# A change to a kernel

A Trainium2 kernel in raw Bass. Each change is traced through the code before it is run; then its result is given, and at the end why.

## The inputs

From the reference program:

~~~python
kernel_name = 'mk_flamingo_gated_d1_seqx_r8_6d6b5d'
~~~

The reference program's inputs, by name, type and shape:

~~~text
x: float32 [4, 256, 256]
ctx_1024: float32 [4, 256, 128]
g_xattn: float32 [1]
g_ffn: float32 [1]
L0_xattn_Wq: float32 [128, 128]
L0_xattn_bq: float32 [128]
L0_xattn_Wk: float32 [128, 128]
L0_xattn_bk: float32 [128]
L0_ffn_rw1: float32 [256, 128]
L0_ffn_rw2: float32 [128, 8]
L0_ffn_w1: float32 [8, 256, 1024]
L0_ffn_b1: float32 [8, 1024]
L0_ffn_w2: float32 [8, 1024, 256]
L0_ffn_b2: float32 [8, 256]
~~~

## The kernel

This version passes the check below. Parts that the changes do not touch are left out, as marked.

~~~python
import concourse.bass as bass
from concourse import mybir
from contextlib import ExitStack
P = 128
B, L, D = 4, 256, 256
C = 128
TOK = B * L
T = TOK // P
N_EXP, HID, TOPK = 8, 1024, 2
DC = D // P
HC = HID // P
RH = 128
EPS = 1e-5
BLOCKS = (TOPK * TOK + N_EXP + N_EXP * (P - 1)) // P
# ... lines 15 to 41 left out
def flamingo_moe_kernel(nc, x, x_turned, ctx_turned, first, rw1, rw2, w1, b1_turned, w2, b2, consts, out):
# ... lines 43 to 47 left out
    with ctx:
# ... lines 49 to 95 left out
        b1T = sb("b1T", [P, HC * N_EXP], F32)
# ... lines 97 to 137 left out
        eb = sb("eb", [P, BLOCKS], I32)
# ... lines 139 to 169 left out
        h_hi = cf[:, :, :].rearrange("p t n -> p (t n)").bitcast(F16).rearrange(
            "p (u c n) -> p u c n", u=2, c=HC)
        h_lo = lnT[:, :, :, :].rearrange("p a b n -> p (a b n)").bitcast(BF16).rearrange(
            "p (u c n) -> p u c n", u=2, c=HC)
# ... lines 174 to 223 left out
        w1_fetched = [sem("w1_fetched0"), sem("w1_fetched1")]
# ... lines 225 to 228 left out
        tr_x, xT_ready, h_done, gelu_done, h_ready, y_done, y_ready = [
            sem(n) for n in ("tr_x", "xT_ready", "h_done", "gelu_done", "h_ready", "y_done", "y_ready")]
# ... lines 231 to 256 left out
        JN = BLOCKS // 2
        LEAST = (TOPK * TOK + N_EXP + P - 1) // P
        LEAST_LAST, LEAST_ODD = (LEAST - 1) // 2, LEAST // 2
        def count(engine, col, least, most):
            return engine.value_load(used_i[0:1, col:col + 1], min_val=0, max_val=most - least) + least
        def last_pair(engine):
            return count(engine, 0, LEAST_LAST, JN - 1)
        def odd_blocks(engine):
            return count(engine, 1, LEAST_ODD, JN)
# ... lines 266 to 269 left out
        NS = N_EXP
        JS = NS // 2
        def static(i):
            return isinstance(i, int) and i < NS
# ... lines 274 to 293 left out
        def _(sp):
# ... lines 295 to 327 left out
            def fetch_w1(j, u):
                e = sp.value_load(eb[0:1, bass.ds(2 * j + u, 1)], min_val=0, max_val=N_EXP - 1)
                if not isinstance(j, int) or j > JS:
                    sp.wait_ge(h_done, 4 * j + 2 * u - 2)
                for h in range(2):
                    sp.dma_start(w1f[:, u, h, :].bitcast(I32).unsqueeze(1),
                                 w1_words[h][:, bass.ds(e, 1), 0:QW]).then_inc(w1_fetched[u], 16)
            sp.wait_ge(eb_ready, 1)
            wait_weights(sp, QUARTERS - 3)
            fetch_w1(JS, 0)
            fetch_w1(JS, 1)
            sp.wait_ge(used_ready, 1)
            jl, odd = last_pair(sp), odd_blocks(sp)
            for u in range(2):
                fetch_w1(JS + 1, u)
# ... lines 343 to 345 left out
            for u in range(2):
                fetch_w1(JS + 2, u)
            for i in range(JS, NS):
# ... lines 349 to 352 left out
            with sp.Fori(JS + 3, JN - 1) as j:
                with sp.If(j < jl):
# ... lines 355 to 357 left out
            with sp.If(jl < odd):
# ... lines 359 to 373 left out
        def _(pool):
# ... lines 375 to 396 left out
            def gather(i, u):
# ... lines 398 to 400 left out
                else:
                    nc.gpsimd.tensor_copy(gcol[:, s:s + 1], gidx[:, bass.ds(i, 1)]).then_inc(gcol_ready, 1)
                    wait(gcol_ready, i - NS + 1)
                    hold(NS + 2 + u)
                    rows = gcol[:, s:s + 1]
                nc.gpsimd.indirect_dma_start(
                    out=xg[:, s, :], out_offset=None, in_=x_table,
                    in_offset=bass.IndirectOffsetOnAxis(ap=rows, axis=0)).then_inc(gathered[s], 16)
# ... lines 409 to 412 left out
            def put(i, u):
# ... lines 414 to 416 left out
                else:
                    nc.gpsimd.tensor_copy(ycol[:, u:u + 1], yidx[:, bass.ds(i, 1)]).then_inc(ycol_ready, 1)
                    wait(ycol_ready, i - NS + 1)
                    rows = ycol[:, u:u + 1]
                wait(y_ready, i + 1)
                hold(i if static(i) else NS + u)
                nc.gpsimd.indirect_dma_start(
                    out=y_table, out_offset=bass.IndirectOffsetOnAxis(ap=rows, axis=0),
# ... lines 425 to 450 left out
            refill(NS, 0, 4, 32)
            refill(NS + 1, 1, 5, 32)
# ... lines 453 to 455 left out
            def pair(j):
                for u in range(2):
                    refill(2 * j + 2 + u, u, 2 * j + u, 16 * (j - 1))
                    put(2 * j - 2 + u, u)
            pool.wait_ge(used_ready, 1)
            jl, odd, used = last_pair(pool), odd_blocks(pool), used_blocks(pool)
            pair(JS)
            nc.gpsimd.memset(zeros, 0.0).then_inc(zeros_ready, 1)
            for u, b in ((0, 2 * jl), (1, 2 * odd - 1)):
                nc.gpsimd.tensor_copy(last_row[:, u:u + 1], yidx[:, bass.ds(b, 1)]).then_inc(row_ready, 1)
            pair(JS + 1)
            pair(JS + 2)
            wait(zeros_ready, 1)
            wait(row_ready, 2)
            for u in range(2):
                nc.gpsimd.indirect_dma_start(
                    out=y_table, out_offset=bass.IndirectOffsetOnAxis(ap=last_row[:, u:u + 1], axis=0),
                    in_=zeros, in_offset=None, bounds_check=ROWS_Y - 1, oob_is_err=False).then_inc(zeros_sent, 16)
            pair(JS + 3)
            wait(weights_sent, 16)
            wait(place_ready, 1)
            for u in range(2):
                nc.gpsimd.indirect_dma_start(
                    out=w_slot[:, u:u + 1], out_offset=None, in_=w_table,
                    in_offset=bass.IndirectOffsetOnAxis(ap=last_i[:, 0, u:u + 1], axis=0)).then_inc(in_w_slot, 16)
            with pool.Fori(JS + 4, JN - 1) as j:
                with pool.If(j < jl):
                    pair(j)
            put(2 * jl - 2, 0)
            with pool.If(2 * jl + 1 < used):
# ... lines 486 to 491 left out
        def _(act):
# ... lines 493 to 590 left out
            def gelu_half(i, u, e, half):
                act.wait_ge(h_done, 2 * i + half + 1)
                for c in range(4):
                    cc = 4 * half + c
                    bias = b1T[:, e * HC + cc:e * HC + cc + 1] if isinstance(e, int) else b1T[:, bass.ds(e * HC + cc, 1)]
# ... lines 596 to 607 left out
            for i in range(NS):
# ... lines 609 to 619 left out
            def gelus(i, u, aside_of_half=None):
                e = act.value_load(eb[0:1, bass.ds(i, 1)], min_val=0, max_val=N_EXP - 1)
# ... lines 622 to 626 left out
            with act.Fori(JS, JN - 1) as j:
                with act.If(j < jl):
# ... lines 629 to 641 left out
            with act.If(used < 2 * jl + 2):
# ... lines 643 to 654 left out
        def _(dve):
# ... lines 656 to 865 left out
            def experts_of_blocks(spare):
# ... lines 867 to 875 left out
                nc.vector.tensor_scalar(eb[:, :], found, float(N_EXP - 1), None, ALU.min).then_inc(eb_ready, 1)
            def used_counts(spare):
# ... lines 878 to 880 left out
                used = ((0, P + LEAST_LAST * 2 * P, 2 * P), (1, LEAST_ODD * 2 * P, 2 * P), (2, LEAST * P, P))
# ... lines 882 to 898 left out
            def xT_copy(i, u):
# ... lines 900 to 902 left out
                nc.vector.tensor_copy(xT[:, u, :].bitcast(I32),
                                      bank[2 + u][:, 0:D].bitcast(I32)).then_inc(xT_ready, 1)
            def hidden_of(u, half):
                return bank[(0 if u == 0 else 6) + half][:, :].rearrange("p (c n) -> p c n", n=P)
            def hidden_low(i, u, half):
                cs = slice(4 * half, 4 * half + 4)
                dve.wait_ge(hh_ready, 2 * i + half + 1)
                nc.vector.tensor_tensor(out=h_lo[:, u, cs, :], in0=hidden_of(u, half), in1=h_hi[:, u, cs, :],
                                        op=ALU.subtract).then_inc(h_ready, 1)
# ... lines 912 to 967 left out
            def places_of_weights():
                for u, b in ((0, 2 * loaded["last_pair"]), (1, 2 * loaded["odd_blocks"] - 1)):
                    step(nc.vector.tensor_copy(last_f[:, u:u + 1], yidx[:, bass.ds(b, 1)]))
# ... lines 971 to 977 left out
            def owners(u, b):
                step(nc.vector.tensor_copy(last_token[:, u:u + 1], gidx[:, bass.ds(b, 1)]))
# ... lines 980 to 994 left out
            ahead = {0: (15,), 1: (18,), 2: (19,), 3: (22,), 4: (25,), 5: (26,), 6: (30,)}
            behind = {0: (17,), 2: (21,), 3: (24,), 5: (28, 29), 6: (31,)}
            for i in range(NS - 1):
                u = i % 2
                for q in ahead[i]:
# ... lines 1000 to 1015 left out
            def pair(j, between=(), behind=()):
                i = 2 * j
                hidden_low(i - 1, 1, 1)
                xT_copy(i + 1, 1)
                hidden_low(i, 0, 0)
                y_copy(i - 1, 1)
                for work in between:
                    work()
                hidden_low(i, 0, 1)
                xT_copy(i + 2, 0)
                hidden_low(i + 1, 1, 0)
                y_copy(i, 0)
                for work in behind:
                    work()
# ... lines 1030 to 1037 left out
            pair(JS, (weights_of_choices, load_last_pair), (load_odd_blocks,))
            jl, odd = loaded["last_pair"], loaded["odd_blocks"]
            pair(JS + 1, (lambda: constant_weights(0), lambda: constant_weights(1)), (constant_sum, places_of_weights))
            pair(JS + 2, (cat_parts,), (lambda: owners(0, 2 * jl), load_used_blocks))
            used = loaded["used_blocks"]
            pair(JS + 3, (lambda: owners(1, 2 * odd - 1),), (constant_parts, constant_choice))
            with dve.Fori(JS + 4, JN - 1) as j:
                with dve.If(j < jl):
                    pair(j)
# ... lines 1047 to 1071 left out
            with dve.If(used < 2 * jl + 2):
# ... lines 1073 to 1089 left out
        def _(pe):
# ... lines 1091 to 1136 left out
                pe.wait_ge(x2_ready, 2 * b + 2)
                if b == 0:
                    pe.wait_ge(in_router, 32)
                for c in range(DC):
                    last = mm(bank[3 + b][:, 0:L], rw1_s[:, c, :], xnT[:, b % 2, c, :], start=(c == 0), stop=(c == DC - 1))
                last.then_inc(rh_done, 1)
            def router_logits(b):
                pe.wait_ge(rh_ready, b + 1)
                for j in range(2):
                    t = 2 * b + j
                    last = mm(bank[1][:, t * N_EXP:(t + 1) * N_EXP], rh[:, b % 3, P * j:P * j + P], rw2_s[:, :],
                              start=True, stop=True)
                last.then_inc(logits, 1)
            project(0)
            energies(0)
            energies(1)
            project(1)
            energies(2)
            probT_tr(0)
            energies(3)
            mix(0)
            probT_tr(1)
            probT_tr(2)
            mix(1)
            probT_tr(3)
            mix(2)
            pe.wait_ge(in_cst, 16)
            xnT_tr(0)
            mix(3)
            router_hidden(0)
            xnT_tr(1)
            keep_busy(4, 1, filler)
            router_hidden(1)
            keep_busy(4, 1, filler)
            xnT_tr(2)
            xnT_tr(3)
            router_logits(0)
            router_hidden(2)
            router_logits(1)
            router_hidden(3)
            router_logits(2)
            mm(tokens_p, ident, tokp1[:, 0, :], start=True, stop=True)
            router_logits(3)
            pe.wait_ge(small_ready, 1)
            keep_busy(12, 0, filler)
            pe.wait_ge(choice_ready, 1)
            n = T * N_EXP
            m2 = M16[:, :, :].rearrange("p t e -> p (t e)")
            mm(bank[4][:, 0:n], upper16[:, :], m2[:, (T - 1) * N_EXP:(2 * T - 1) * N_EXP], start=True, stop=False)
            for s in range(1, T):
                mm(bank[4][:, 0:n], ones16[:, :], m2[:, (T - 1 - s) * N_EXP:(2 * T - 1 - s) * N_EXP],
                   start=False, stop=(s == T - 1))
            mm(bank[4][:, P:P + n], ones16[:, :], m2[:, (T - 1) * N_EXP:(2 * T - 1) * N_EXP],
               start=True, stop=True).then_inc(counted, 1)
            pe.wait_ge(choice_ready, 2)
            mm(bank[5][:, 0:P], ones16[:, :], E16[:, :, :, :].rearrange("p k t e -> p (k t e)"), start=True, stop=True)
            keep_busy(8, 0, filler)
            pe.wait_ge(onehot_ready, 1)
            mm(bank[0][:, 0:N_EXP], col0[:, :], dumb[:, :], start=True, stop=False)
            for kt in range(TOPK * T):
                if kt % 4 == 0:
                    pe.wait_ge(onehot_ready, kt // 4 + 1)
                    keep_busy(1, 1, filler)
                last = mm(bank[0][:, 0:N_EXP], ohr[:, kt, :], oh_first[:, kt // T, kt % T, :], start=False,
                          stop=(kt == TOPK * T - 1))
            last.then_inc(codes_done, 1)
            keep_busy(14, 1, filler)
            def rest_of_codes():
                pe.wait_ge(rest_ready, 1)
                for kt in range(TOPK * T):
                    last = mm(bank[4][:, D:D + REST], ohr[:, kt, :], oh_rest[:, kt, :], start=(kt == 0),
                              stop=(kt == TOPK * T - 1))
                last.then_inc(codes_done, 1)
            def tokens_tr(i, u):
                s = xg_slot(i, u)
                pe.wait_ge(*tokens_in(i, u))
                for c in range(2 * DC):
                    if c < DC:
                        last = tr(bank[2 + u][:, :].bitcast(F16)[:, P * c:P * c + P], xg[:, s, P * c:P * c + P], ident16[:, :])
                    else:
# ... lines 1217 to 1231 stand in the diff
                cs = slice(c * P, (c + 1) * P)
                for d in range(DC):
                    if e is None:
                        wh, wl = w1f_hi[u][:, d, cs], w1f_lo[u][:, d, cs]
                    else:
                        wh, wl = w1_hi[:, e, d, cs], w1_lo[:, e, d, cs]
                    mm(o, wh, xh[:, d, :], start=(d == 0), stop=False)
                    mm(o, wh, xl[:, d, :], start=False, stop=False)
# ... lines 1240 to 1315 stand in the diff
                mm(bank[OUT_BANK[q]][:, D:2 * D], catT[:, P * t + P:P * t + 2 * P], cb_split, start=False, stop=False)
            def owned_by(u, final):
                pe.wait_ge(high_y[u], 1)
                pe.wait_ge(low_y[u], 1)
                for t in range(T):
                    o = bank[OUT_BANK[t // 2]][:, (t % 2) * D:(t % 2 + 1) * D]
                    mm(o, owner[:, u, t, :], yw_hi[u], start=False, stop=False)
                    last = mm(o, owner[:, u, t, :], yw_lo[u], start=False, stop=(final and t % 2 == 1))
                    if final and t % 2:
                        last.then_inc(all_added, 1)
            def first_constants():
                pe.wait_ge(cb_ready, 2)
                pe.wait_ge(catT_ready, 2)
                constants_of(0)
# ... lines 1330 to 1337 stand in the diff
                owned_by(1, False)
# ... lines 1339 to 1350 stand in the diff
                owned_by(0, False)
                owned_by(1, True)
def shape_constants():
    import numpy as np
    c = np.zeros((P, C_ALL), np.float32)
    p = np.arange(P)
    c[:, C_ID:C_ID + P] = np.eye(P)
    c[:, C_UP:C_UP + P] = p[:, None] <= p[None, :]
    c[:, C_IOTA:C_IOTA + P] = p[None, :]
    e = np.arange(N_EXP)
    c[:, C_DESC:C_DESC + N_EXP] = N_EXP - e
    lt = np.zeros((N_EXP, N_EXP + 1), np.float32)
    lt[:, :N_EXP] = P * (e[None, :] < e[:, None])
    lt[:, N_EXP] = P * (N_EXP - 1)
    c[:, C_LT:C_LT + N_EXP * (N_EXP + 1)] = lt.reshape(-1)
    c[:, C_THR:C_THR + N_EXP] = P * (1 + e)
    c[:, C_BLK:C_BLK + BLOCKS] = P * np.arange(BLOCKS)
    t = np.arange(T)
    token = 1 + L * (t // 2)[None, :] + 2 * p[:, None] + (t % 2)[None, :]
    c[:, C_TOK:C_TOK + TOPK * T] = np.concatenate([token, -token], axis=1)
    c[e, C_DUM + e] = ZERO_TOKEN + e
    c[:, C_END:C_END + N_EXP] = P
    c[:, C_TILE:C_TILE + T] = -(1 + L * (t // 2) + t % 2)[None, :]
    for g, part in enumerate(PARTS_B):
        c[CAT * g:CAT * (g + 1), C_PART + part] = 1
    return c
def kernel(**inputs):
    import numpy as _np
    import concourse.bacc as _bacc
    from concourse import mybir as _mybir
    from concourse.bass_utils import run_bass_kernel_spmd as _run
    nc = _bacc.Bacc("TRN2", target_bir_lowering=False, num_devices=1)
    given = {name: _np.asarray(a) for name, a in inputs.items()}
    x = given["x"]
    laid_out = {
        "x": x,
        "x_turned": x.reshape(B, P, 2, DC, P).transpose(4, 0, 3, 2, 1).reshape(P, B * L * DC),
        "ctx_turned": given["ctx_1024"].reshape(TOK, C).T,
        "first": _np.concatenate(
            [given["L0_xattn_Wq"].T, given["L0_xattn_Wk"].T, given["L0_xattn_bq"][:, None], given["L0_xattn_bk"][:, None],
             _np.broadcast_to(given["g_xattn"], (P, 1)), _np.broadcast_to(given["g_ffn"], (P, 1))], axis=1),
        "rw1": given["L0_ffn_rw1"],
        "rw2": given["L0_ffn_rw2"],
        "w1": given["L0_ffn_w1"],
        "b1_turned": given["L0_ffn_b1"].reshape(N_EXP * HC, P).T,
        "w2": given["L0_ffn_w2"],
        "b2": given["L0_ffn_b2"],
    }
    arrays, args = {}, []
    for name, a in laid_out.items():
        a = _np.ascontiguousarray(a)
        arrays[f"in_{name}"] = a
        args.append(nc.dram_tensor(f"in_{name}", a.shape, _mybir.dt.from_np(a.dtype), kind="ExternalInput").ap())
    a = shape_constants()
    arrays["in_consts"] = a
    args.append(nc.dram_tensor("in_consts", a.shape, _mybir.dt.from_np(a.dtype), kind="ExternalInput").ap())
    args.append(nc.dram_tensor("out_0", (B, L, D), _mybir.dt.float32, kind="ExternalOutput").ap())
    flamingo_moe_kernel(nc, *args)
    r = _run(nc, [arrays], core_ids=[0])
    return r.results[0]["out_0"]
~~~

## The check

Each version is built for the chip and then run in the instruction-level simulator with its race detector on. The run must end, and the outputs must be finite and agree with the reference within bounds. A version can fail by a data race, a semaphore race, a deadlock, NaN or inf, wrong values, a read of memory that it has not written, or a refusal by the build. The simulator fills memory that was never written with NaN and refuses most reads of bytes that still belong to an earlier tile. The race detector takes semaphore waits and drains, with what follows from them, as order. Queue order serves between TensorE's matmuls and transposes, except in the row-tile case below; on another engine it does not order a compute instruction's write after an earlier compute instruction's read, whatever the distance. It also counts as data races, when nothing orders them, two engines on one PSUM bank and 32-partition quadrant, reads included; two matmuls from different row tiles of one tiling mode into one bank and quadrant; and two Pool instructions in which different Q7 cores both read or both write the same 16 partitions, the cores being counted from each operand's start partition. A wait on an engine's compute instruction covers its earlier compute instructions. Most reads of SBUF or PSUM bytes last written under another tensor's name are refused, padding included.

## Change 1, to the kernel above

~~~diff
--- before.py
+++ after.py
@@ -1217,15 +1217,15 @@
                         last = tr(bank[2 + u][:, :].bitcast(BF16)[:, P * c:P * c + P],
                                   xg[:, s, P * c:P * c + P].bitcast(BF16), identb[:, :])
                 last.then_inc(tr_x, 1)
-            experts = [pe.alloc_register(f"expert_{n}") for n in ("before", "even")]
-            def load_experts(j):
-                for k, r in enumerate(experts):
-                    pe.load(r, eb[0:1, bass.ds(2 * j - 1 + k, 1)])
-            def up(i, u, e, c):
+            def load_experts():
+                ahead = [pe.alloc_register(f"expert_{n}") for n in range(NS, 2 * (JN - 1))]
+                last = [pe.alloc_register(f"expert_{n}") for n in ("before_last", "last_even", "last_odd")]
+                pe.load(ahead, eb[0:1, NS:2 * (JN - 1)])
+                pe.load(last, eb[0:1, bass.ds(2 * jl - 1, 3)])
+                return [[pe.snap(r, min_val=0, max_val=N_EXP - 1) for r in rs] for rs in (ahead, last)]
+            def up(i, u, e, c, x_count):
                 if c == 0:
-                    pe.wait_ge(xT_ready, i + 1)
-                    if e is None:
-                        pe.wait_ge(w1_fetched[u], 16 * (i - u) - 32 * (JS - 1))
+                    pe.wait_ge(xT_ready, x_count)
                 xh = xT[:, u, 0:D].rearrange("p (d n) -> p d n", d=DC)
                 xl = xT[:, u, D:2 * D].bitcast(BF16).rearrange("p (d n) -> p d n", d=DC)
                 o = bank[(0 if u == 0 else 6) + c // 4][:, (c % 4) * P:(c % 4 + 1) * P]
@@ -1240,76 +1240,83 @@
                     last = mm(o, wl, xh[:, d, :], start=False, stop=(d == DC - 1))
                 if c % 4 == 3:
                     last.then_inc(h_done, 1)
-            def down(i, u, e, c):
-                if c % 4 == 0:
-                    pe.wait_ge(h_ready, 2 * i + c // 4 + 1)
+            def down(u, e, c, w1_next=None):
                 o = bank[4 + u][:, 0:D]
                 ex = e if isinstance(e, int) else bass.ds(e, 1)
                 mm(o, h_hi[:, u, c, :], w2_hi[:, ex, 1, c, :], start=(c == 0), stop=False)
                 mm(o, h_hi[:, u, c, :], w2_lo[:, ex, 1, c, :], start=False, stop=False)
+                if w1_next is not None:
+                    pe.wait_ge(w1_fetched[1 - u], w1_next)
                 last = mm(o, h_lo[:, u, c, :], w2_hi[:, ex, 1, c, :], start=False, stop=(c == HC - 1))
                 if c == HC - 1:
                     last.then_inc(y_done, 1)
-            def ups(i, u, e, half):
+            def ups(i, u, e, half, x_count, h_count=None):
                 for c in range(4 * half, 4 * half + 4):
-                    up(i, u, e, c)
-            def downs(i, u, e, half):
+                    if h_count is not None and c % 4 == 3:
+                        pe.wait_ge(h_ready, h_count)
+                    up(i, u, e, c, x_count)
+            def downs(u, e, half, w1_next=None):
                 for c in range(4 * half, 4 * half + 4):
-                    down(i, u, e, c)
+                    down(u, e, c, w1_next if c == HC - 1 else None)
+            def w1_count(j):
+                return 32 * j - 32 * (JS - 1)
             tokens_tr(0, 0)
             for i in range(NS):
                 u = i % 2
                 wait_weights(pe, QPE * i + 1)
                 for half in range(2):
-                    ups(i, u, i, half)
+                    ups(i, u, i, half, i + 1, 2 * i - 1 + half if i else None)
                     if half == 0:
                         if i == 0:
                             pe.wait_ge(elg_ready, 1)
                         tokens_tr(i + 1, 1 - u)
                     if i:
                         wait_weights(pe, QPE * i - 2 + half)
-                        downs(i - 1, 1 - u, i - 1, half)
+                        downs(1 - u, i - 1, half, w1_count(JS) if i == NS - 1 else None)
                     if i == 4 and half == 0:
                         pe.wait_ge(y_ready, 3)
                         rest_of_codes()
                     if i == NS - 1 and half == 0:
                         pe.wait_ge(eb_ready, 1)
-                        pe.reg_mov(experts[0], NS - 1)
-                        pe.load(experts[1], eb[0:1, 2 * JS:2 * JS + 1])
                         pe.wait_ge(used_ready, 1)
                         jl = last_pair(pe)
                         used = used_blocks(pe)
-            def first_half(j, between=None):
-                ea, eb_ = [pe.snap(r, min_val=0, max_val=N_EXP - 1) for r in experts]
-                for half in range(2):
-                    ups(2 * j, 0, None, half)
-                    if half == 0:
-                        tokens_tr(2 * j + 1, 1)
-                    downs(2 * j - 1, 1, ea, half)
-                    if half == 0 and between:
-                        between()
-                return eb_
+                        expert_of, last_experts = load_experts()
+            def half_block(i, u, e, half, x_count, h_count, w1_next, between=None):
+                ups(i, u, None, half, x_count, h_count)
+                if half == 0:
+                    tokens_tr(i + 1, 1 - u)
+                downs(1 - u, e, half, w1_next)
+                if between:
+                    between()
             def pair(j):
-                i = 2 * j
-                eb_ = first_half(j)
-                load_experts(j + 1)
-                for half in range(2):
-                    ups(i + 1, 1, None, half)
-                    if half == 0:
-                        tokens_tr(i + 2, 0)
-                    downs(i, 0, eb_, half)
+                ea, eb_ = [NS - 1 if 2 * j + k < NS else expert_of[2 * j + k - NS] for k in (-1, 0)]
+                half_block(2 * j, 0, ea, 0, 2 * j + 1, 4 * j - 1, None)
+                half_block(2 * j, 0, ea, 1, 2 * j + 1, 4 * j, w1_count(j))
+                half_block(2 * j + 1, 1, eb_, 0, 2 * j + 2, 4 * j + 1, None)
+                half_block(2 * j + 1, 1, eb_, 1, 2 * j + 2, 4 * j + 2, w1_count(j + 1))
+            def pairs_up_to_last(j):
+                if j < JN - 1:
+                    with pe.If(j < jl):
+                        pair(j)
+                        pairs_up_to_last(j + 1)
             wait_weights(pe, QUARTERS - 1)
-            with pe.Fori(JS, JN - 1) as j:
-                with pe.If(j < jl):
-                    pair(j)
+            for j in range(JS, LEAST_LAST):
+                pair(j)
+            pairs_up_to_last(LEAST_LAST)
             def cat_tr():
                 pe.wait_ge(cat_split_ready, 4)
-                pe.wait_ge(xT_ready, 2 * jl + 2)
+                pe.wait_ge(xT_ready, x_count[1])
                 for t in range(T):
                     last = tr(aside[t // 4].bitcast(BF16)[0:KCAT, P * (t % 4):P * (t % 4) + P], cat_split[:, t, :],
                               identb[:, :])
                 last.then_inc(tr_cat, 1)
-            eb_ = first_half(jl, cat_tr)
+            x_count = [pe.snap(2 * jl + 1), pe.snap(2 * jl + 2)]
+            h_count = [pe.snap(4 * jl - 1 + n) for n in range(4)]
+            w1_next = [pe.snap(w1_count(jl))]
+            ea, eb_, el = last_experts
+            half_block(2 * jl, 0, ea, 0, x_count[0], h_count[0], None, cat_tr)
+            half_block(2 * jl, 0, ea, 1, x_count[0], h_count[1], None)
             def constants_of(q):
                 t = 2 * q
                 mm(bank[OUT_BANK[q]][:, :], catT[:, P * t:P * t + P], cb_wide, start=True, stop=False)
@@ -1330,8 +1337,9 @@
                 constants_of(1)
             with pe.If(used < 2 * jl + 2):
                 first_constants()
-                for c in range(HC):
-                    down(2 * jl, 0, eb_, c)
+                for half in range(2):
+                    pe.wait_ge(h_ready, h_count[2 + half])
+                    downs(0, eb_, half)
                 constants_of(2)
                 constants_of(3)
                 pe.wait_ge(owner_ready, 2 * T // FOUR)
@@ -1339,12 +1347,14 @@
                 owned_by(0, True)
             with pe.Else():
                 for half in range(2):
-                    ups(2 * jl + 1, 1, None, half)
-                    downs(2 * jl, 0, eb_, half)
-                el = pe.value_load(eb[0:1, bass.ds(2 * jl + 1, 1)], min_val=0, max_val=N_EXP - 1)
+                    if half == 0:
+                        pe.wait_ge(w1_fetched[1], w1_next[0])
+                    ups(2 * jl + 1, 1, None, half, x_count[1], h_count[2 + half])
+                    downs(0, eb_, half)
                 first_constants()
-                for c in range(HC):
-                    down(2 * jl + 1, 1, el, c)
+                for half in range(2):
+                    pe.wait_ge(h_ready, 4 * jl + 3 + half)
+                    downs(1, el, half)
                 constants_of(2)
                 constants_of(3)
                 pe.wait_ge(owner_ready, 2 * T // FOUR)
~~~

### Trace

Step 1. The hunks in order.
- `load_experts` now loads 14 registers from `eb[0:1, 8:22]` and 3 from `eb` at `2*jl-1`.
- `up` takes `x_count` and loses its `w1_fetched[u]` wait.
- `down` loses its `h_ready` wait and gains an optional `pe.wait_ge(w1_fetched[1 - u], w1_next)` before its last matmul.
- `ups` waits on `h_ready` before c%4==3. `downs` passes `w1_next` at c==7 only.
- The static loop passes counts, with `w1_count(JS)` at i=7.
- `first_half` and the looped `pair` become `half_block`, an unrolled `pair` and nested Ifs.
- The tail uses snapped `x_count`, `h_count` and `w1_next`, and its own `w1_fetched[1]` wait in the Else.

Step 2. Constants. TOK=1024, T=8, BLOCKS=(2048+8+1016)/128=24, JN=12, NS=8, JS=4. LEAST=2183//128=17, so LEAST_LAST=8 and LEAST_ODD=8. `jl` lies in 8..11.

Step 3. Are the expert indices right? `ahead` covers blocks 8..21. `pair(4)` takes 7 (an int) and `expert_of[0]`, block 8. `pair(7)` takes blocks 13 and 14, entries 5 and 6. `pair(10)` takes 19 and 20, entries 11 and 12, inside 14. `last` starts at 2*jl-1 and takes three: 21, 22, 23 for jl=11, inside `eb`'s 24 columns. They serve as `ea, eb_, el`. The reads follow `pe.wait_ge(eb_ready, 1)`, and `jl` is set just before the call. The register supply is not stated, so no finding rests on it.

Step 4. Does the trip count still agree with the other engines? `range(4, 8)` is static and always below jl≥8. `pairs_up_to_last(8)` nests j=8, 9, 10 under `j < jl`. That is the same set as the old Fori with an If.

Step 5. `xT_ready`. The old value was i+1. The new calls give 2j+1 and 2j+2, and the tail gives 2jl+1 and 2jl+2. `cat_tr` uses `x_count[1]`=2jl+2, defined before the call. These agree.

Step 6. `h_ready`. The old down of block i-1 in `half` waited 2(i-1)+half+1 = 2i-1+half, which the static loop passes. For `pair(j)` the four values 4j-1, 4j, 4j+1, 4j+2 match blocks 2j-1 and 2j. In the tail, `h_count[2+half]` = 4jl+1+half fits block 2jl, and 4jl+3+half fits block 2jl+1. Could the earlier placement deadlock? Before c=7 of `ups(i, half 1)` PE needs `hidden_low(i-1, …, 1)`. The DVE pair puts that before `xT_copy(i+1)`, and it depends on the previous block's `h_done`. Before c=3 of half 0 it needs `hidden_low(i-1, …, 0)`, which follows `xT_copy(i)`, whose tokens were turned one block earlier. No cycle.

Step 7. `w1_fetched`. SP fills `w1f[:, u, h, :]` with two DMAs of 16 each, on `w1_fetched[u]`. Old wait before block i=2j+u: `16 * (i - u) - 32 * (JS - 1)` = 32j-96, on index u. Block 8 needed `w1_fetched[0]`≥32, and block 9 `w1_fetched[1]`≥32. The new count `w1_count(j)` is also 32j-96. Which index does the new wait use?

Step 8. At i=7, u=1. The call is `downs(1 - u, i - 1, half, w1_count(JS) …)`, so inside `down` u=0. The line `pe.wait_ge(w1_fetched[1 - u], w1_next)` becomes `w1_fetched[1]`≥32. The next ups is `half_block(8, 0, …)`, which reads `w1f_hi[0]` and `w1f_lo[0]`. Its data is signalled on `w1_fetched[0]`, on which PE has not waited.

Step 9. Does something else order it? `up(8, …, c=0)` waits only on `xT_ready`≥9. `wait_weights(pe, QUARTERS - 1)` concerns the resident weights. The fetch for u=0 is issued before that for u=1 on SP, but the Trainium skill's DMA page says completion is not FIFO per issuing engine and only the full increment means the data landed. Waiting on `w1_fetched[1]` therefore proves nothing for buffer 0. In the printed lines only this `down` and the Else wait on `w1_fetched`, and SP's `fetch_w1` waits on `h_done`. SP's lines 343-345 and 349-352 are left out; nothing printed carries the order to PE.

Step 10. A middle trip. At the end of block 8, `half_block(8, 0, ea, 1, …, w1_count(4))` runs a down with u=1 and waits `w1_fetched[0]`≥32, after the ups of block 8 have read it. At the end of block 9 it waits `w1_fetched[1]`≥64, then block 10 reads buffer 0 without a wait on its own index. Block 9 is covered by the wait made at i=7. Every even block lacks a wait on its own index, and this repeats for each pair.

Step 11. Further consequences. `fetch_w1(5, 0)` issues at `h_done`≥18, the ups of block 8. PE's `w1_fetched[0]`≥32 wait may come after those increments start. That may be a later semaphore race.

Step 12. The last pair. `pair(jl-1)` ends with `w1_fetched[1]`≥`w1_count(jl)`. SP handles the last odd block under `with sp.If(jl < odd)`. For an odd number n of used blocks, jl=(n-1)/2=odd, and the u=1 fetch would seem not to be issued, leaving PE waiting. The body is left out and n depends on data, so this hang is possible only, and later.

Step 13. The tail. The Else waits `w1_fetched[1]`≥`w1_next[0]` before the ups of block 2jl+1, the correct index. Block 2jl itself relies on the wrong wait of `pair(jl-1)`.

Step 14. Ranking. The first fault met is PE reading `w1f` half 0 in block 8 with no order after the DMA that writes it. It holds on every schedule and for any routing, since blocks 8..15 always run. The possible semaphore race and the possible hang come later. Values may well be right by timing, as the fetch is issued early, but between a DMA and PE the race detector takes only waits and drains, with what follows from them, as order. The forecast is a data race on `w1f`.

Verdict before the run: it fails with a data race (chance of passing: 4 in 100).

### Result

The version deadlocked.

~~~text
DeadlockException: Deadlock detected!
simulate(): machine quiescent with 8 timeline(s) still parked — deadlock:
  The program has branches, so an instruction said to be still to come may never run.
  Core 0: PE is stuck at I-4775 (Matmult, kernel.py:1250): w1_fetched1 (Sem162) is 160 and must be >= 192. SP I-432 (DMACopy, kernel.py:333) would have added 16, but SP has gone past it and it hasn't run.
  Core 0: ACT is stuck at I-6075 (FusedRegOps, just before kernel.py:597): h_done (Sem176) is 36 and must be >= 37. PE I-4803 (Matmult, kernel.py:1240) would add 1, but comes 25 instructions after I-4775, where PE is stuck; 11 more instructions would add to it.
  Core 0: PL is stuck at I-926 (TensorTensor, kernel.py:396): y_ready (Sem180) is 16 and must be >= 17. DVE I-2265 (TensorCopy, kernel.py:915) adds 1 on each pass of its loop, and DVE is stuck in that loop at I-6105; 2 more instructions would add to it.
  Core 0: DVE is stuck at I-6105 (FusedRegOps, just before kernel.py:915): y_done (Sem179) is 16 and must be >= 17. PE I-4775 (Matmult, kernel.py:1250) would add 1, but PE is stuck at it; 8 more instructions would add to it.
  Core 0: SP is stuck at I-6030 (FusedRegOps, just before kernel.py:366): scattered0 (Sem170) is 96 and must be >= 112. PL I-929 (DMACopy, kernel.py:423) would add 16, but comes 2 instructions after I-926, where PL is stuck.
~~~

## Trying a fix

Steps 8 and 12 found it: `w1_fetched[1 - u]` is the wrong buffer. `pair(8)` demands `w1_count(9)` = 192 of `w1_fetched1`, which stops at 160 once SP passes its odd fetch. The down's own `u` names the next block's buffer at every call, so one index cures all.

~~~diff
--- before.py
+++ after.py
@@ -1247,5 +1247,5 @@
                 mm(o, h_hi[:, u, c, :], w2_lo[:, ex, 1, c, :], start=False, stop=False)
                 if w1_next is not None:
-                    pe.wait_ge(w1_fetched[1 - u], w1_next)
+                    pe.wait_ge(w1_fetched[u], w1_next)
                 last = mm(o, h_lo[:, u, c, :], w2_hi[:, ex, 1, c, :], start=False, stop=(c == HC - 1))
                 if c == HC - 1:
~~~

Block 8 now waits for `w1_fetched[0]` at 32, and every later block for its own buffer, with the counts of the old code. The even fetch for block 2*jl always exists, while the odd one is awaited only in the Else. SP refills after `h_done`, which PE raises after these waits, so a semaphore race is ruled out too. The left-out SP lines and a fault hidden behind the deadlock remain the risk. Chance of passing: 90 in 100.

The patched version passed the check.

The run confirms that the one index removes the deadlock and that the checker finds no race; it was not run on a chip. The patch cures the fault and keeps the whole change: early waits, unrolled pairs and register loads stay. "The even fetch for block 2*jl always exists" rested on left-out SP lines.

## Why change 1 failed

A wait for an increment that never runs cannot end; the rule comes from the code and the message, and a chip would hang as well (not run). Before the change, each `up` with `e is None` waited at c == 0 on `w1_fetched[u]` for its own block, inside that block. PE therefore asked for an odd block's fetch only once it had reached the block, and with an odd total it never reaches block `2 * jl + 1`.

The trace in hindsight. Step 14 ranked the faults wrongly. Steps 7 to 10 found the wrong index, and step 12 derived this very hang but called it "possible only, and later"; step 14 kept it behind a race said to hold "on every schedule".

The run reports no race of steps 9 and 14, although `h_done` at 36 shows that the `ups` of blocks 8 to 17 had run under the checker. Step 9 is right that PE does not wait on slot 0's own count, and that completion is not FIFO in general. Its "proves nothing" is too strong: the Trainium skill's DMA page also says that each engine's increment lands after that engine's earlier writes. The two fetches have one shape and one queue, so slot 1's full count may cover slot 0's earlier data. Whether a chip would read slot 0 too early is not shown (not run). The message names the deadlock alone and reports no race; why none was reported, it does not show.

What could be weighed beforehand was step 12's arithmetic: `w1_count(jl)` on slot 1 needs a fetch that an odd count does not make. The count itself depends on the data.

Step 11's semaphore race was not reported either. The patched version does not have step 11's late wait: it waits on slot 0 before the `ups` whose `h_done` releases that slot's next fetch, so the later increments are ordered after the wait.

To carry over. When a wait moves out of the consumer into an earlier instruction of alternating slots, recompute the slot index from the caller and check that the last trip's fetch really runs for both an odd and an even count. When one wrong index may yield both a race and a hang, do not rank the hang last because it depends on the data.
